# A change to a kernel

A Trainium2 kernel in raw Bass. Each change is traced through the code before it is run; then its result is given, and at the end why.

## The inputs

From the reference program:

~~~python
kernel_name = 'mk_vit_tower_cls_d1_tok_img768_r4_4b7ce9'
~~~

The reference program's inputs, by name, type and shape:

~~~text
x: float32 [64, 3, 224, 224]
cls_tok: float32 [1, 1, 192]
L0_tok_W_lin: float32 [192, 768]
L0_tok_b_lin: float32 [192]
L0_tok_cls_token: float32 [1, 192]
L0_attn_w_qkv: float32 [576, 192]
L0_attn_w_proj: float32 [192, 192]
L0_attn_b_proj: float32 [192]
L0_ffn_w_in: float32 [1024, 192]
L0_ffn_g_in: float32 [192]
L0_ffn_w_out: float32 [192, 512]
L0_ffn_g_out: float32 [512]
~~~

## The kernel

This version passes the check below. Parts that the changes do not touch are left out, as marked.

~~~python
from contextlib import ExitStack
import numpy as np
import concourse.bass as bass
from concourse import mybir
ALU = mybir.AluOpType
ACT = mybir.ActivationFunctionType
F32 = mybir.dt.float32
F32R = mybir.dt.float32r
BF16 = mybir.dt.bfloat16
AX = mybir.AxisListType
IMGS = 64
GRID = 14
PATCHES = GRID * GRID
TOKENS = PATCHES + 2
TT = TOKENS // 2
TILE = 128
TILES = IMGS * TOKENS // TILE
KDIM = 768
KC = KDIM // 128
D = 192
DC = D // 2
REST = D - 128
HEADS = 12
DH = D // HEADS
GROUPS = 3
PAIRS = HEADS // 2
QK = 2 * D
FF = 512
FC = FF // 128
# ... lines 30 to 32 left out
MAGIC = 12582912.0
BANK = 512
KEEP = 4
LATE = 1
# ... lines 37 to 40 left out
TBUF = 4
# ... lines 42 to 44 left out
VSLOT = 3
VRING = 6
VHEAD = 2 * DH
VROW = HEADS * VHEAD
DENS = HEADS * TOKENS // 22
QRING = 4 * TOKENS
ORING = 8 * TILE
def first_image(i):
    return TILE * i // TOKENS
def final_image(i):
    return (TILE * i + TILE - 1) // TOKENS
def final_tile(b):
    return (TOKENS * b + TOKENS - 1) // TILE
def half_steps():
# ... lines 59 to 78 stand in the diff
    return [when.index(s)] if s in when else []
def token_runs(i):
    runs, p = [], 0
    while p < TILE:
        half, at = divmod((TILE * i + p) % TOKENS, TT)
        n = min(TILE - p, TT - at)
# ... lines 85 to 87 left out
def qk_count(i):
    return sum(32 * len(pieces(TILE * n, TILE, QRING)) for n in range(i % 2, i + 1, 2))
def beyond(i):
    return max(0, TILE * i % XPLACES + TILE - XPLACES)
def pieces(at, size, ring):
    at %= ring
    n = min(size, ring - at)
# ... lines 95 to 101 stand in the diff
    return sum(len(token_runs(n)) for n in range(i % ring, i + 1, ring))
def tab_count(i):
    return 16 * (i // TABS + 1) + (16 * (3 * len(token_runs(0)) - 1) if i % TABS == 0 else 0)
def build(nc, ins, out):
    (x_d, wlin_d, bias_d, wqkv_d, wproj_d, bproj_d, win_d, wout_d, gin_d, gout_d,
     cos_d, sin_d, ident_d, onehot_d) = ins
    out_rows = out.rearrange("a n d -> (a n) d")
    tab_d = nc.dram_tensor("joined", (2 * TOKENS, TAB), F32, kind="Internal").ap()
    rden_d = nc.dram_tensor("rden_kept", (2, 4, GROUPS * TOKENS), F32, kind="Internal").ap()
    with ExitStack() as ctx:
        def sb(name, shape, dt=F32):
            return ctx.enter_context(nc.sbuf_tensor(name, shape, dt))
        def pb(name, shape, dt=F32):
            return ctx.enter_context(nc.psum_tensor(name, shape, dt))
# ... lines 116 to 124 stand in the diff
        ident = sb("ident", [128, 128])
        identb = sb("identb", [128, 128], BF16)
        ones = sb("ones", [128, 128])
        mhalf = sb("mhalf", [128, 1])
        wabs = sb("wabs", [128, 2])
        wmean = sb("wmean", [128, 2])
        wscale = sb("wscale", [128, 2])
        wstep = sb("wstep", [128, 2])
        xp = sb("xp", [128, KC, XPLACES + TILE])
# ... lines 134 to 147 stand in the diff
        vaug = sb("vaug", [TT, VRING, 2, VROW])
        prob = sb("prob", [TT, 2, HEADS, TOKENS])
        osb = sb("osb", [128, 2, GROUPS, TOKENS])
# ... lines 151 to 155 left out
        st1 = sb("st1", [128, TBUF, 6])
        mv1 = sb("mv1", [128, TBUF, 2])
# ... lines 158 to 160 left out
        st2 = sb("st2", [128, TBUF, 6])
        mv2 = sb("mv2", [128, TBUF, 2])
        ve2 = sb("ve2", [128, TBUF])
        rstd2 = sb("rstd2", [128, TBUF])
        u = sb("u", [128, TBUF, D])
# ... lines 166 to 168 left out
        sx = sb("sx", [128, TBUF])
# ... lines 170 to 181 stand in the diff
        ss = sb("ss", [128, TBUF])
# ... lines 183 to 194 left out
        yiT = sb("yiT", [128, 2, FC, TILE], BF16)
        score = pb("score", [128, 4, BANK])
        turn = pb("turn", [128, 4, BANK])
        turnb = turn[:, :, :].bitcast(BF16)
# ... lines 199 to 203 left out
        weights_ready = sem("weights_ready")
        wsum_ready = sem("wsum_ready")
# ... lines 206 to 214 left out
        h_ready = sem("h_ready")
        stats1 = sem("stats1")
        norm1 = sem("norm1")
# ... lines 218 to 224 stand in the diff
        qkT_cleared = sem("qkT_cleared")
# ... lines 226 to 232 stand in the diff
        nmaxT_copied = sem("nmaxT_copied")
# ... lines 234 to 240 stand in the diff
        o_copied = sem("o_copied")
# ... lines 242 to 249 left out
        h2_ready = sem("h2_ready")
        stats2 = sem("stats2")
# ... lines 252 to 260 left out
        xiT_copied = sem("xiT_copied")
        ffin_ready = sem("ffin_ready")
        tanh_ready = sem("tanh_ready")
        ag_ready = sem("ag_ready")
        y_ready = sem("y_ready")
# ... lines 266 to 272 left out
        yiT_copied = sem("yiT_copied")
# ... lines 274 to 282 stand in the diff
        def _(sp):
            def load(b):
                if b >= XSLOT:
                    sp.wait_ge(embedded, final_tile(b - XSLOT) + 1)
# ... lines 287 to 313 left out
            def place_v(i):
                sp.wait_ge(v_copied, i + 1)
                over = (TILE * (i + 1) - 1) // TOKENS - VRING
# ... lines 317 to 322 left out
            def place_qk(i):
# ... lines 324 to 326 left out
                over = (TILE * (i + 1) - 1 - QRING) // TOKENS
# ... lines 328 to 333 left out
            def place_o(b):
# ... lines 335 to 347 left out
            def place_rec(b):
# ... lines 349 to 356 left out
            def place_max(b):
                sp.wait_ge(nmaxT_copied, b + 1)
                place = TOKENS * b % QRING
# ... lines 360 to 362 left out
            def store(i):
                sp.wait_ge(out_ready, i + 1)
                if i >= TBUF:
                    sp.wait_ge(stored[i % TBUF], 16 * (i // TBUF))
                sp.dma_start(out_rows[TILE * i:TILE * (i + 1), :], h[:, i % HRING, :]).then_inc(stored[i % TBUF], 16)
# ... lines 368 to 374 left out
                load_tab(i)
# ... lines 376 to 418 stand in the diff
                if score_freed[0] is not None:
                    pe.wait_ge(*score_freed[0])
                score_freed[0] = (freed, count)
# ... lines 422 to 433 stand in the diff
                if i == 0:
# ... lines 435 to 437 left out
                for b in range(first_image(i), final_image(i) + 1):
                    if i > 0:
# ... lines 440 to 446 stand in the diff
                        pe.wait_ge(loaded_embed, 16)
                        pe.wait_ge(x_loaded[0], 16)
                    last = pe.matmul(turn[:, k, 0:D], xp[:, c, place:place + TILE], wlin[:, c, :],
                                     start=(c == 0), stop=(c == KC - 1))
                last.then_inc(embedded, 1)
            def transpose_xn(i):
# ... lines 453 to 480 stand in the diff
                    for r in range(4):
                        rows = slice(32 * r, 32 * r + 31)
                        last = pe.matmul(score[0:TT, r, t * TOKENS:(t + 1) * TOKENS],
                                         qkTr[rows, g, place + t * TT:place + (t + 1) * TT],
                                         qkTr[rows, GROUPS + g, place:place + TOKENS], start=True, stop=True)
# ... lines 486 to 492 stand in the diff
            def exp_scores(n):
                b, g = divmod(n, GROUPS)
                pe.wait_ge(nmax_placed[b % 2], 16 * GROUPS * (b // 2 + 1))
                take_score(exp_done, n + 1)
                place = TOKENS * b % QRING
                for t in range(2):
                    for r in range(4):
                        rows = slice(32 * r, 32 * r + 32)
                        last = pe.matmul(score[0:TT, r, t * TOKENS:(t + 1) * TOKENS],
# ... lines 502 to 520 stand in the diff
                        last = pe.matmul(turn[32 * r:32 * r + 32, k, 0:TOKENS], vaug[:, b % VRING, t, VHEAD * hd:VHEAD * hd + VHEAD],
                                         prob[:, t, hd, :], start=(t == 0), stop=(t == 1), skip_group_check=True)
# ... lines 523 to 529 stand in the diff
                    .then_inc(proj_ready, 1)
            def transpose_xr(i):
# ... lines 532 to 555 stand in the diff
                last.then_inc(yiT_ready, 1)
            def ffn_out(i):
# ... lines 558 to 564 stand in the diff
                last.then_inc(ffout_ready, 1)
            pe.wait_ge(setup_pool, SETUP_POOL)
            pe.wait_ge(setup_dve, 1)
# ... lines 568 to 625 stand in the diff
                    act.wait_ge(qk_placed[i % 2], qk_count(i - 2))
                act.activation(qkd[:, i % 2, :, :], turn[:, bank_of["qkT", i], 0:QK].rearrange("p (g n) -> p g n", g=GROUPS),
                               ACT.Copy).then_inc(qkT_copied, 1)
            def copy_maxT(b):
                act.wait_ge(nmaxT_ready, b + 1)
                if b >= 2:
                    act.wait_ge(nmax_placed[b % 2], 16 * GROUPS * (b // 2))
                act.activation(nmaxT[:, b % 2, :], turn[0:HEADS, bank_of["nmaxT", b], 0:TOKENS], ACT.Copy).then_inc(nmaxT_copied, 1)
            def exps(n):
                b, g = divmod(n, GROUPS)
                act.wait_ge(st_ready, n + 1)
                if b >= 1:
                    act.wait_ge(pv_ready, n - GROUPS + 1)
                act.activation(prob[:, :, 4 * g:4 * g + 4, :].rearrange("p t r n -> p r t n"),
# ... lines 640 to 650 stand in the diff
                if b >= 2:
                    act.wait_ge(den_placed[b % 2], 16 * (b // 2))
                    act.wait_ge(num_placed[b % 2], 32 * (b // 2))
                act.activation(osb[:, b % 2, g, :], turn[:, bank_of["pv", n], 0:TOKENS], ACT.Copy).then_inc(o_copied, 1)
            def copy_xiT(i):
# ... lines 656 to 662 stand in the diff
                act.wait_ge(qx, 4 * i + 4)
                if i >= 2:
                    act.wait_ge(ag_ready, i - 1)
                act.activation(th[:, i % 2, :], turn[:, bank_of["ffin", i] + 1, :], ACT.Tanh, scale=fxh[:, i % TBUF:i % TBUF + 1])\
                    .then_inc(tanh_ready, 1)
            def sum_squares(i):
                act.wait_ge(y_ready, i + 1)
                if i >= 1:
                    act.wait_ge(ss_ready, i)
                act.activation(junk[:, :], y[:, i % 2, :], ACT.Square, accum_out=ss[:, i % TBUF:i % TBUF + 1])\
                    .then_inc(ss_ready, 1)
            def round_x(i):
                act.wait_ge(qx, 4 * i + 4)
                if i >= 1:
                    act.wait_ge(xi_ready, i)
                act.activation(xr[:, :], u[:, i % TBUF, :], ACT.Copy, scale=sx[:, i % TBUF:i % TBUF + 1],
                               bias=MAGIC).then_inc(xr_ready, 1)
            def even_x(i):
                act.wait_ge(xr_ready, i + 1)
                if i >= 2:
                    act.wait_ge(xiT_ready, i - 1)
                act.activation(xi[:, i % 2, :], xr[:, :], ACT.Copy, bias=-MAGIC).then_inc(xi_ready, 1)
            def even_y(i):
                act.wait_ge(yr_ready, i + 1)
                if i >= 2:
                    act.wait_ge(yiT_ready, i - 1)
                act.activation(yi[:, i % 2, :], yr[:, :], ACT.Copy, bias=-MAGIC).then_inc(yi_ready, 1)
            def round_y(i):
                act.wait_ge(qy, 4 * i + 4)
                if i >= 1:
                    act.wait_ge(yi_ready, i)
                act.activation(yr[:, :], yg[:, i % 2, :], ACT.Copy, scale=sy[:, i % TBUF:i % TBUF + 1],
                               bias=MAGIC).then_inc(yr_ready, 1)
            def copy_yiT(i):
                act.wait_ge(yiT_ready, i + 1)
                if i >= 2:
                    act.wait_ge(ffout_ready, i - 1)
                act.activation(yiT[:, i % 2, :, :], turnb[:, bank_of["yiT", i], 0:FF].rearrange("p (c n) -> p c n", c=FC),
                               ACT.Copy).then_inc(yiT_copied, 1)
            act.dma_start(wlin[:, 0:KC // 2, :], wlin_d[:, 0:KC // 2, :]).then_inc(begun_embed, 16)
            act.dma_start(wlin[:, KC // 2:KC, :], wlin_d[:, KC // 2:KC, :]).then_inc(loaded_embed, 16)
            for copy in range(2):
                rows = tab_d[copy * TOKENS:(copy + 1) * TOKENS, :].rearrange("(h a) c -> a h c", h=2)
# ... lines 706 to 716 stand in the diff
                    act.dma_start(t[TT:128, :], d[0:128 - TT, :]).then_inc(loaded_ffn, 16)
            act.wait_ge(setup_pool, SETUP_POOL)
# ... lines 719 to 767 stand in the diff
            def scale_weights():
                dve.wait_ge(wsum_ready, 2)
                dve.tensor_scalar(wmean[:, 0:1], turn[:, bank_of["win"], 0:1], 1.0 / (2 * FF * D), EPS_Q, ALU.mult,
                                  ALU.max).then_inc(weights_ready, 1)
                dve.tensor_scalar(wmean[:, 1:2], turn[:, bank_of["wout"], 0:1], 1.0 / (FF * D), EPS_Q, ALU.mult,
                                  ALU.max).then_inc(weights_ready, 1)
                dve.wait_ge(weights_ready, 2)
                dve.reciprocal(wscale[:, :], wmean[:, :]).then_inc(setup_dve, 1)
# ... lines 776 to 782 stand in the diff
                dve.tensor_scalar(win[:, :, :], win[:, :, :], MAGIC + 1.0, MAGIC - 1.0, ALU.min, ALU.max)\
                    .then_inc(setup_dve, 1)
                dve.wait_ge(setup_dve, 8)
                dve.tensor_scalar(winq[:, :, :], win[:, :, :], MAGIC, None, ALU.subtract).then_inc(weights_ready, 1)
            def round_wout():
                dve.tensor_scalar(wout[:, :, :], wout[:, :, :], wscale[:, 1:2], MAGIC, ALU.mult, ALU.add)\
# ... lines 789 to 794 left out
            def add_bias(i):
                dve.wait_ge(embedded, i + 1)
                dve.wait_ge(tab_loaded[i % TABS], tab_count(i))
                if i >= HRING:
                    dve.wait_ge(stored[i % TBUF], 16 * ((i - HRING) // TBUF + 1))
                dve.tensor_tensor(h[:, i % HRING, :], turn[:, bank_of["embed", i], 0:D], tab[:, i % TABS, 0:D], ALU.add).then_inc(h_ready, 1)
            def stats(i, entered, st, mv, done):
                dve.wait_ge(entered, i + 1)
                dve.bn_stats(st[:, i % TBUF, :], h[:, i % HRING, :]).then_inc(done, 1)
                dve.wait_ge(done, 2 * i + 1)
                dve.bn_aggr(mv[:, i % TBUF, :], st[:, i % TBUF, :]).then_inc(done, 1)
            def row_max(n):
# ... lines 807 to 813 left out
            def invert(b):
                dve.wait_ge(den_placed[b % 2], 16 * (b // 2 + 1))
                if b >= 2:
                    dve.wait_ge(rden_stored[b % 2], 16 * (b // 2))
                dve.reciprocal(rden[:, b % 2, :], den[:, b % 2, :]).then_inc(rden_ready, 1)
            def normalise(b):
                dve.wait_ge(num_placed[b % 2], 32 * (b // 2 + 1))
                dve.wait_ge(rec_placed[b % 2], 48 * (b // 2 + 1))
                over = (TOKENS * (b + 1) - 1 - ORING) // TILE
# ... lines 823 to 827 left out
            def residual(i):
                dve.wait_ge(proj_ready, i + 1)
                dve.tensor_tensor(h[:, i % HRING, :], turn[:, bank_of["proj", i], 0:D], h[:, i % HRING, :], ALU.add).then_inc(h2_ready, 1)
            def gain_x(i):
# ... lines 832 to 838 left out
                dve.tensor_reduce(amax[:, i % TBUF:i % TBUF + 1], u[:, i % TBUF, :], AX.X, ALU.max,
                                  apply_absolute_value=True).then_inc(amax_ready, 1)
# ... lines 841 to 855 left out
            def gated(i):
                dve.wait_ge(tanh_ready, i + 1)
                dve.scalar_tensor_tensor(out=ag[:, i % 2, :], in0=th[:, i % 2, :], scalar=1.0, in1=turn[:, bank_of["ffin", i] + 1, :],
                                         op0=ALU.add, op1=ALU.mult).then_inc(ag_ready, 1)
# ... lines 860 to 863 left out
                dve.tensor_tensor(y[:, i % 2, :], ag[:, i % 2, :], turn[:, bank_of["ffin", i], :], ALU.mult).then_inc(y_ready, 1)
            def max_y(i):
                dve.wait_ge(yg_ready, i + 1)
                dve.tensor_reduce(amaxy[:, i % TBUF:i % TBUF + 1], yg[:, i % 2, :], AX.X, ALU.max,
                                  apply_absolute_value=True).then_inc(amaxy_ready, 1)
            def quant_y(i):
                dve.wait_ge(amaxy_ready, i + 1)
                dve.wait_ge(norm3, 5 * i + 5)
                quant_scalars(i, qy, amaxy, kap3, ay, ry, sy, fy, wstep[:, 1:2])
            def finish(i):
                dve.wait_ge(ffout_ready, i + 1)
                dve.wait_ge(qy, 4 * i + 4)
                dve.scalar_tensor_tensor(out=h[:, i % HRING, :], in0=turn[:, bank_of["ffout", i], 0:D],
                                         scalar=fy[:, i % FBUF:i % FBUF + 1], in1=h[:, i % HRING, :],
                                         op0=ALU.mult, op1=ALU.add).then_inc(out_ready, 1)
# ... lines 879 to 883 left out
            dve.memset(qkT[:, 0:GROUPS, :], 0.0).then_inc(qkT_cleared, 1)
            dve.memset(qkT[:, GROUPS:2 * GROUPS, :], 1.0).then_inc(qkT_cleared, 1)
            for s in range(-1, STEPS):
                if s == SUM_STEP:
                    sum_weights()
                if s == SUM_STEP + 1:
                    scale_weights()
                if s == SUM_STEP + 2:
# ... lines 892 to 929 stand in the diff
            pool.memset(mhalf[:, :], -0.5).then_inc(setup_pool, 1)
            pool.wait_ge(setup_pool, SETUP_POOL)
            def norm_x(i):
                c = slice(i % TBUF, i % TBUF + 1)
                pool.wait_ge(stats1, 2 * i + 2)
                pool.tensor_scalar(ve1[:, c], mv1[:, i % TBUF, 1:2], LN_EPS, None, ALU.add).then_inc(norm1, 1)
                pool.tensor_scalar(nm1[:, c], mv1[:, i % TBUF, 0:1], -1.0, None, ALU.mult).then_inc(norm1, 1)
# ... lines 937 to 943 left out
            def rotate(i):
# ... lines 945 to 951 left out
                src = qk[:, i % 2, :].rearrange("p (h e f) -> p h e f", e=DH // 2, f=2)
                pool.tensor_tensor(ropec[:, :].rearrange("p (h e f) -> p h e f", e=DH // 2, f=2), src, cos, ALU.mult)\
                    .then_inc(rope_parts, 1)
                pool.tensor_tensor(ropes[:, :].rearrange("p (h e f) -> p h e f", e=DH // 2, f=2), src[:, :, :, ::-1],
                                   sin, ALU.mult).then_inc(rope_parts, 1)
                pool.wait_ge(rope_parts, 2 * i + 2)
# ... lines 958 to 970 stand in the diff
                pool.tensor_scalar(ve2[:, c], mv2[:, i % TBUF, 1:2], 1.0 + NORM_EPS, LN_EPS * NORM_EPS,
                                   ALU.mult, ALU.add).then_inc(norm2, 1)
                pool.wait_ge(norm2, 2 * i + 1)
                pool.tensor_tensor(rstd2[:, c], ve2[:, c], mhalf[:, :], ALU.pow).then_inc(norm2, 1)
            def gain_y(i):
                pool.wait_ge(y_ready, i + 1)
                if i >= 2:
                    pool.wait_ge(yr_ready, i - 1)
                pool.tensor_tensor(yg[:, i % 2, :], y[:, i % 2, :], gout[:, :], ALU.mult).then_inc(yg_ready, 1)
            def norm_y(i):
                c = slice(i % TBUF, i % TBUF + 1)
                pool.wait_ge(qx, 4 * i + 4)
                pool.tensor_scalar(kap[:, c], fxh[:, c], fxh[:, c], 2.0, ALU.mult, ALU.mult).then_inc(norm3, 1)
                pool.wait_ge(norm3, 5 * i + 1)
                pool.wait_ge(ss_ready, i + 1)
                pool.tensor_scalar(vsq[:, c], ss[:, c], kap[:, c], kap[:, c], ALU.mult, ALU.mult).then_inc(norm3, 1)
                pool.wait_ge(norm3, 5 * i + 2)
                pool.tensor_scalar(vmean[:, c], vsq[:, c], 1.0 / FF, NORM_EPS, ALU.mult, ALU.add).then_inc(norm3, 1)
                pool.wait_ge(norm3, 5 * i + 3)
                pool.tensor_tensor(vpow[:, c], vmean[:, c], mhalf[:, :], ALU.pow).then_inc(norm3, 1)
# ... lines 991 to 1008 stand in the diff
    freq = np.repeat(freq, 2, axis=-1)
# ... lines 1010 to 1056 left out
~~~

## The check

Each version is built for the chip and then run in the instruction-level simulator with its race detector on. The run must end, and the outputs must be finite and agree with the reference within bounds. A version can fail by a data race, a semaphore race, a deadlock, NaN or inf, wrong values, a read of memory that it has not written, or a refusal by the build. The simulator fills memory that was never written with NaN and refuses most reads of bytes that still belong to an earlier tile. The race detector takes semaphore waits and drains, with what follows from them, as order. Queue order serves between TensorE's matmuls and transposes, except in the row-tile case below; on another engine it does not order a compute instruction's write after an earlier compute instruction's read, whatever the distance. It also counts as data races, when nothing orders them, two engines on one PSUM bank and 32-partition quadrant, reads included; two matmuls from different row tiles of one tiling mode into one bank and quadrant; and two Pool instructions in which different Q7 cores both read or both write the same 16 partitions, the cores being counted from each operand's start partition. A wait on an engine's compute instruction covers its earlier compute instructions. Most reads of SBUF or PSUM bytes last written under another tensor's name are refused, padding included.

## Change 1, to the kernel above

~~~diff
--- before.py
+++ after.py
@@ -59,20 +59,20 @@
     top, turn, soft, out = [], [], [], []
     for b in range(IMGS):
         for g in range(GROUPS):
-            top.append(max(top[-1] + 1 if top else 0, 2 * (final_tile(b) + 4) + 2))
+            top.append(max(top[-1] + 1 if top else 0, 2 * final_tile(b) + 6))
         turn.append(top[-1])
         for g in range(GROUPS):
             soft.append(max(soft[-1] + 1 if soft else 0, turn[-1] + 2))
-        out.append(soft[-1] + 7)
+        out.append(soft[-1] + 4)
     return top, turn, soft, out
 MAX_AT, NMAX_AT, EXP_AT, OUT_AT = half_steps()
 def projection_steps():
     steps = []
     for i in range(TILES):
-        steps.append(max(steps[-1] + 1 if steps else 0, (OUT_AT[final_image(i)] + -1) // 2))
+        steps.append(max(steps[-1] + 1 if steps else 0, (OUT_AT[final_image(i)] + 2) // 2))
     return steps
 PROJ_AT = projection_steps()
-STEPS = PROJ_AT[-1] + 9
+STEPS = PROJ_AT[-1] + 5
 def tile_at(s):
     return [s] if 0 <= s < TILES else []
 def at(when, s):
@@ -95,7 +95,6 @@
     return [(at, 0, n)] + ([(0, n, size - n)] if n < size else [])
 def copies(stretches, size, ring):
     return np.cumsum([len(pieces(size * n, size, ring)) for n in range(stretches)]).tolist()
-Q_COPIES = copies(TILES, TILE, QRING)
 O_COPIES = copies(IMGS, TOKENS, ORING)
 MARGINS = np.cumsum([beyond(i) > 2 for i in range(TILES)]).tolist()
 def runs_loaded(i, ring):
@@ -116,9 +115,9 @@
         def sem(name):
             return ctx.enter_context(nc.semaphore(name))
         wlin = sb("wlin", [128, KC, D])
-        wqkv = sb("wqkv", [DC, 2, 3 * D])
+        wqkv = sb("wqkv", [128, 3, 3 * DC])
         wproj = sb("wproj", [128, 2, D])
-        winq = sb("winq", [DC, 2, 2 * FF], BF16)
+        winq = sb("winq", [128, 3, FF], BF16)
         woutq = sb("woutq", [128, FC, D], BF16)
         gin = sb("gin", [128, D])
         gout = sb("gout", [128, FF])
@@ -134,14 +133,14 @@
         tab = sb("tab", [128, TABS, TAB])
         h = sb("h", [128, HRING, D])
         xn = sb("xn", [128, 2, D])
-        xT = sb("xT", [DC, 2, 2, TILE])
+        xT = sb("xT", [128, 2, 2, TILE])
         qk = sb("qk", [128, 2, QK])
         ropec = sb("ropec", [128, QK])
         ropes = sb("ropes", [128, QK])
         qkp = sb("qkp", [128, 2, QK])
         qkd = sb("qkd", [128, 2, GROUPS, TILE])
         qkT = sb("qkT", [128, 2 * GROUPS, QRING])
-        qkTr = sb("qkTr", [128, 2 * GROUPS, QRING], F32R)
+        qkTr = qkT[:, :, :].bitcast(F32R)
         nmax = sb("nmax", [TT, 2, 2, HEADS])
         nmaxT = sb("nmaxT", [HEADS, 2, TOKENS])
         vt = sb("vt", [128, VSLOT, VROW])
@@ -170,12 +169,12 @@
         fxh = sb("fxh", [128, TBUF])
         xr = sb("xr", [128, D])
         xi = sb("xi", [128, 2, D], BF16)
-        xiT = sb("xiT", [DC, TBUF, 2, TILE], BF16)
+        xiT = sb("xiT", [128, TBUF, 2, TILE], BF16)
         early = sb("early", [128, 3, 2 * FF])
         th = early[:, 0, :].rearrange("p (a f) -> p a f", a=2)
         ag = early[:, 1, :].rearrange("p (a f) -> p a f", a=2)
         y = early[:, 2, :].rearrange("p (a f) -> p a f", a=2)
-        win = early[0:DC, 0:2, :]
+        win = early[:, 0:2, :].rearrange("p a f -> p (a f)")[:, 0:3 * FF].rearrange("p (k f) -> p k f", k=3)
         wout = early[:, 2, 0:FC * D].rearrange("p (c d) -> p c d", c=FC)
         junk = sb("junk", [128, FF])
         yg = sb("yg", [128, 2, FF])
@@ -218,7 +217,7 @@
         xn_ready = sem("xn_ready")
         xnT_ready = sem("xnT_ready")
         xT_copied = sem("xT_copied")
-        qk_ready = sem("qk_ready")
+        qkv_ready = sem("qkv_ready")
         qk_copied = sem("qk_copied")
         rope_parts = sem("rope_parts")
         rope_done = sem("rope_done")
@@ -226,7 +225,6 @@
         qkT_ready = sem("qkT_ready")
         qkT_copied = sem("qkT_copied")
         qk_placed = [sem(f"qk_placed{p}") for p in range(2)]
-        qkT_rounded = sem("qkT_rounded")
         maxin_ready = sem("maxin_ready")
         max_done = sem("max_done")
         nmaxT_ready = sem("nmaxT_ready")
@@ -234,7 +232,6 @@
         nmax_placed = [sem(f"nmax_placed{p}") for p in range(2)]
         st_ready = sem("st_ready")
         exp_done = sem("exp_done")
-        v_ready = sem("v_ready")
         v_copied = sem("v_copied")
         v_placed = [sem(f"v_placed{p}") for p in range(VSLOT)]
         pv_ready = sem("pv_ready")
@@ -274,9 +271,9 @@
         ffout_ready = sem("ffout_ready")
         out_ready = sem("out_ready")
         SETUP_POOL = 2
-        ATTN_LOADS = 16 * 6
-        FFN_LOADS = 16 * 6
-        SUM_STEP = 7
+        ATTN_LOADS = 16 * 11
+        FFN_LOADS = 16 * 11
+        SUM_STEP = 5
         bank_of = {}
         block = ctx.enter_context(nc.Block())
         @block.sync
@@ -376,43 +373,43 @@
             load(2)
             load(XSLOT)
             for s in range(-1, STEPS):
-                for b in at(OUT_AT, 2 * s + 5):
-                    place_o(b)
                 for b in at(NMAX_AT, 2 * s - 1):
                     place_max(b)
-                for b in at(OUT_AT, 2 * s + 4):
+                for i in at(PROJ_AT, s - 4):
+                    store(i)
+                for i in tile_at(s - 2):
+                    place_v(i)
+                for b in at(OUT_AT, 2 * s + 2):
                     place_o(b)
-                for i in tile_at(s - 4):
-                    place_qk(i)
                 for b in at(OUT_AT, 2 * s + 3):
-                    place_rec(b)
-                for i in tile_at(s - 4):
-                    place_v(i)
+                    place_o(b)
                 for b in at(NMAX_AT, 2 * s):
                     place_max(b)
-                for b in at(OUT_AT, 2 * s + 5):
+                for b in at(OUT_AT, 2 * s + 2):
                     keep_rden(b)
-                for b in at(OUT_AT, 2 * s + 4):
+                for b in at(OUT_AT, 2 * s + 3):
                     keep_rden(b)
-                for i in tile_at(s + 1):
+                for i in tile_at(s - 2):
+                    place_qk(i)
+                for i in tile_at(s + 3):
                     prepare(i)
-                for i in at(PROJ_AT, s - 7):
-                    store(i)
-                for b in at(OUT_AT, 2 * s + 4):
+                for b in at(OUT_AT, 2 * s + 2):
+                    place_rec(b)
+                for b in at(OUT_AT, 2 * s + 3):
                     place_rec(b)
             for p in range(TBUF):
                 sp.wait_ge(stored[p], 16 * len(range(p, TILES, TBUF)))
         @block.tensor
         def _(pe):
             last_turn = [0] * 4
-            freed_by = [None] * 4
-            def take(use, size, freed, count):
-                k = min(range(5 - size), key=lambda n: (max(last_turn[n:n + size]), sum(last_turn[n:n + size])))
+            freed_by = [{}] * 4
+            def take(use, size, freed, count, kept=0):
+                k = min(range(0, 4, size), key=lambda n: (max(last_turn[n:n + size]), sum(last_turn[n:n + size])))
                 for n in range(k, k + size):
-                    if freed_by[n] is not None:
-                        pe.wait_ge(*freed_by[n])
-                    freed_by[n] = (freed, count) if freed else None
-                    last_turn[n] = len(bank_of) + 1
+                    for copied in freed_by[n]:
+                        pe.wait_ge(copied, freed_by[n][copied])
+                    freed_by[n] = {copied: count for copied in freed}
+                    last_turn[n] = len(bank_of) + 1 + kept
                 bank_of[use] = k
                 return k
             def take_score(freed, count):
@@ -422,12 +419,12 @@
             score_freed = [None]
             def weight_sums():
                 pe.wait_ge(setup_dve, 3)
-                k = take("win", 1, weights_ready, 1)
-                pe.matmul(turn[:, k, 0:1], ones[0:DC, :], wabs[0:DC, 0:1], start=True, stop=True).then_inc(wsum_ready, 1)
-                k = take("wout", 1, weights_ready, 2)
+                k = take("win", 1, (weights_ready,), 1)
+                pe.matmul(turn[:, k, 0:1], ones[:, :], wabs[:, 0:1], start=True, stop=True).then_inc(wsum_ready, 1)
+                k = take("wout", 1, (weights_ready,), 2)
                 pe.matmul(turn[:, k, 0:1], ones[:, :], wabs[:, 1:2], start=True, stop=True).then_inc(wsum_ready, 1)
             def keep_busy(s):
-                k = take(("idle", s), 1, None, 0)
+                k = take(("idle", s), 1, (), 0)
                 for c in range(KEEP):
                     pe.matmul(turn[:, k, 0:D], ident[:, :], wlin[:, c, :], start=True, stop=True)
             def embed(i):
@@ -440,7 +437,7 @@
                         pe.wait_ge(x_loaded[b % XSLOT], 16 * (b // XSLOT + 1))
                 if beyond(i) > TOKENS - PATCHES:
                     pe.wait_ge(margin_loaded, 16 * MARGINS[i])
-                k = take(("embed", i), 1, h_ready, i + 1)
+                k = take(("embed", i), 1, (h_ready,), i + 1)
                 place = TILE * i % XPLACES
                 for c in range(KC):
                     if i == 0 and c == KC // 2:
@@ -453,28 +450,32 @@
                 if i == 0:
                     pe.wait_ge(loaded_attn, ATTN_LOADS)
                 pe.wait_ge(xn_ready, i + 1)
-                k = take(("xnT", i), 1, xT_copied, i + 1)
+                k = take(("xnT", i), 1, (xT_copied,), i + 1)
                 for c in range(2):
-                    last = pe.transpose(turn[0:DC, k, c * TILE:(c + 1) * TILE], xn[:, i % 2, c * DC:(c + 1) * DC],
+                    last = pe.transpose(turn[:, k, c * TILE:(c + 1) * TILE], xn[:, i % 2, c * REST:c * REST + 128],
                                         ident[:, :])
                 last.then_inc(xnT_ready, 1)
-            def project_qk(i):
+            def project_qkv(i):
                 pe.wait_ge(xT_copied, i + 1)
-                k = take(("qk", i), 1, qk_copied, i + 1)
-                for c in range(2):
-                    last = pe.matmul(turn[:, k, 0:QK], xT[:, i % 2, c, :], wqkv[:, c, 0:QK],
-                                     start=(c == 0), stop=(c == 1))
-                last.then_inc(qk_ready, 1)
+                k = take(("qkv", i), 2, (qk_copied, v_copied), i + 1)
+                for half in range(2):
+                    pe.matmul(turn[:, k + half, 0:3 * DC], xT[:, i % 2, half, :], wqkv[:, half, :], start=True, stop=False)
+            def rest_of_qkv(i):
+                k = bank_of["qkv", i]
+                pe.matmul(turn[:, k, 0:3 * DC], xT[REST:128, i % 2, 1, :], wqkv[REST:128, 2, :], start=False, stop=True)
+                pe.matmul(turn[:, k + 1, 0:3 * DC], xT[0:REST, i % 2, 0, :], wqkv[0:REST, 2, :], start=False, stop=True)\
+                    .then_inc(qkv_ready, 1)
             def transpose_qk(i):
                 pe.wait_ge(rope_done, i + 1)
-                k = take(("qkT", i), 1, qkT_copied, i + 1)
+                k = take(("qkT", i), 1, (qkT_copied,), i + 1)
                 for c in range(GROUPS):
                     last = pe.transpose(turn[:, k, c * TILE:(c + 1) * TILE], qkp[:, i % 2, c * 128:(c + 1) * 128],
                                         ident[:, :])
                 last.then_inc(qkT_ready, 1)
             def max_scores(n):
                 b, g = divmod(n, GROUPS)
-                pe.wait_ge(qkT_rounded, Q_COPIES[final_tile(b)])
+                for i in range(max(final_tile(b) - 1, 0), final_tile(b) + 1):
+                    pe.wait_ge(qk_placed[i % 2], qk_count(i))
                 take_score(max_done, n + 1)
                 place = TOKENS * b % QRING
                 for t in range(2):
@@ -486,7 +487,7 @@
                 last.then_inc(maxin_ready, 1)
             def transpose_max(b):
                 pe.wait_ge(max_done, 3 * b + 3)
-                k = take(("nmaxT", b), 1, nmaxT_copied, b + 1)
+                k = take(("nmaxT", b), 1, (nmaxT_copied,), b + 1)
                 for t in range(2):
                     last = pe.transpose(turn[0:HEADS, k, t * TT:(t + 1) * TT], nmax[:, b % 2, t, :], ident[0:TT, 0:TT])
                 last.then_inc(nmaxT_ready, 1)
@@ -502,19 +503,12 @@
                                          qkT[rows, GROUPS + g, place + t * TT:place + (t + 1) * TT],
                                          qkT[rows, g, place:place + TOKENS], start=True, stop=True)
                 last.then_inc(st_ready, 1)
-            def project_v(i):
-                pe.wait_ge(xT_copied, i + 1)
-                k = take(("v", i), 1, v_copied, i + 1)
-                for c in range(2):
-                    last = pe.matmul(turn[:, k, 0:D], xT[:, i % 2, c, :], wqkv[:, c, QK:3 * D],
-                                     start=(c == 0), stop=(c == 1))
-                last.then_inc(v_ready, 1)
             def weigh_values(n):
                 b, g = divmod(n, GROUPS)
                 pe.wait_ge(exp_done, n + 1)
                 for i in range(TOKENS * b // TILE, final_tile(b) + 1):
                     pe.wait_ge(v_placed[i % VSLOT], 16 * runs_loaded(i, VSLOT))
-                k = take(("pv", n), 1, o_copied, n + 1)
+                k = take(("pv", n), 1, (o_copied,), n + 1)
                 for t in range(2):
                     for r in range(4):
                         hd = 4 * g + r
@@ -523,7 +517,7 @@
                 last.then_inc(pv_ready, 1)
             def project_out(i):
                 pe.wait_ge(onT_ready, O_COPIES[final_image(i)])
-                k = take(("proj", i), 1, h2_ready, i + 1)
+                k = take(("proj", i), 1, (h2_ready,), i + 1)
                 place = TILE * i % ORING
                 pe.matmul(turn[:, k, 0:D], onT[:, 0, place:place + TILE], wproj[:, 0, :], start=True, stop=False)
                 pe.matmul(turn[:, k, 0:D], onT[0:REST + 1, 1, place:place + TILE], wproj[0:REST + 1, 1, :], start=False, stop=True)\
@@ -532,24 +526,26 @@
                 if i == 0:
                     pe.wait_ge(ident_ready, 1)
                 pe.wait_ge(xi_ready, i + 1)
-                k = take(("xiT", i), 1, xiT_copied, i + 1)
+                k = take(("xiT", i), 1, (xiT_copied,), i + 1)
                 for c in range(2):
-                    last = pe.transpose(turnb[0:DC, k, c * TILE:(c + 1) * TILE], xi[:, i % 2, c * DC:(c + 1) * DC],
+                    last = pe.transpose(turnb[:, k, c * TILE:(c + 1) * TILE], xi[:, i % 2, c * REST:c * REST + 128],
                                         identb[:, :])
                 last.then_inc(xiT_ready, 1)
             def ffn_in(i):
                 if i == 0:
                     pe.wait_ge(weights_ready, 4)
                 pe.wait_ge(xiT_copied, i + 1)
-                k = take(("ffin", i), 2, y_ready, i + 1)
+                k = take(("ffin", i), 2, (y_ready,), i + 1, kept=4)
                 for half in range(2):
-                    for c in range(2):
-                        last = pe.matmul(turn[:, k + half, :], xiT[:, i % TBUF, c, :],
-                                         winq[:, c, half * FF:(half + 1) * FF], start=(c == 0), stop=(c == 1))
-                last.then_inc(ffin_ready, 1)
+                    pe.matmul(turn[:, k + half, :], xiT[:, i % TBUF, half, :], winq[:, half, :], start=True, stop=False)
+            def rest_of_ffn_in(i):
+                k = bank_of["ffin", i]
+                pe.matmul(turn[:, k, :], xiT[REST:128, i % TBUF, 1, :], winq[REST:128, 2, :], start=False, stop=True)
+                pe.matmul(turn[:, k + 1, :], xiT[0:REST, i % TBUF, 0, :], winq[0:REST, 2, :], start=False, stop=True)\
+                    .then_inc(ffin_ready, 1)
             def transpose_yr(i):
                 pe.wait_ge(yi_ready, i + 1)
-                k = take(("yiT", i), 1, yiT_copied, i + 1)
+                k = take(("yiT", i), 1, (yiT_copied,), i + 1)
                 for c in range(FC):
                     last = pe.transpose(turnb[:, k, c * TILE:(c + 1) * TILE], yi[:, i % 2, c * 128:(c + 1) * 128],
                                         identb[:, :])
@@ -558,7 +554,7 @@
                 if i == 0:
                     pe.wait_ge(weights_ready, 4)
                 pe.wait_ge(yiT_copied, i + 1)
-                k = take(("ffout", i), 1, out_ready, i + 1)
+                k = take(("ffout", i), 1, (out_ready,), i + 1)
                 for c in range(FC):
                     last = pe.matmul(turn[:, k, 0:D], yiT[:, i % 2, c, :], woutq[:, c, :],
                                      start=(c == 0), stop=(c == FC - 1))
@@ -568,58 +564,60 @@
             for s in range(-1, STEPS):
                 if s == SUM_STEP + 1:
                     weight_sums()
-                for i in tile_at(s - 3):
-                    project_qk(i)
-                for i in tile_at(s - 4):
-                    transpose_qk(i)
                 for n in at(MAX_AT, 2 * s):
                     max_scores(n)
                 for n in at(EXP_AT, 2 * s - 2):
                     weigh_values(n)
-                for i in at(PROJ_AT, s - 2):
-                    ffn_in(i)
                 for n in at(EXP_AT, 2 * s - 1):
                     weigh_values(n)
+                for i in at(PROJ_AT, s):
+                    project_out(i)
+                for i in at(PROJ_AT, s - 3):
+                    transpose_yr(i)
+                for i in tile_at(s - 1):
+                    transpose_xn(i)
                 for n in at(EXP_AT, 2 * s):
                     exp_scores(n)
-                for i in at(PROJ_AT, s):
-                    project_out(i)
-                for i in tile_at(s - 3):
-                    project_v(i)
-                for i in tile_at(s - 2):
-                    transpose_xn(i)
                 for b in at(NMAX_AT, 2 * s):
                     transpose_max(b)
+                for i in tile_at(s):
+                    embed(i)
+                for i in tile_at(s - 2):
+                    transpose_qk(i)
                 for n in at(MAX_AT, 2 * s + 1):
                     max_scores(n)
-                for i in tile_at(s):
-                    embed(i)
-                for i in at(PROJ_AT, s - 7):
-                    ffn_out(i)
-                if s >= TILES + LATE:
-                    keep_busy(s)
                 for i in at(PROJ_AT, s - 1):
-                    transpose_xr(i)
-                for i in at(PROJ_AT, s - 5):
-                    transpose_yr(i)
+                    ffn_in(i)
+                for i in tile_at(s - 1):
+                    project_qkv(i)
+                for i in at(PROJ_AT, s - 1):
+                    rest_of_ffn_in(i)
+                for i in tile_at(s - 1):
+                    rest_of_qkv(i)
                 for n in at(EXP_AT, 2 * s + 1):
                     exp_scores(n)
                 for b in at(NMAX_AT, 2 * s + 1):
                     transpose_max(b)
+                for i in at(PROJ_AT, s - 3):
+                    ffn_out(i)
+                for i in at(PROJ_AT, s):
+                    transpose_xr(i)
+                if s >= TILES + LATE:
+                    keep_busy(s)
         @block.scalar
         def _(act):
             def copy_xT(i):
                 act.wait_ge(xnT_ready, i + 1)
                 if i >= 2:
-                    act.wait_ge(qk_ready, i - 1)
-                    act.wait_ge(v_ready, i - 1)
-                act.activation(xT[:, i % 2, :, :], turn[0:DC, bank_of["xnT", i], 0:2 * TILE].rearrange("p (c n) -> p c n", c=2),
+                    act.wait_ge(qkv_ready, i - 1)
+                act.activation(xT[:, i % 2, :, :], turn[:, bank_of["xnT", i], 0:2 * TILE].rearrange("p (c n) -> p c n", c=2),
                                ACT.Copy).then_inc(xT_copied, 1)
             def copy_qk(i):
-                act.wait_ge(qk_ready, i + 1)
+                act.wait_ge(qkv_ready, i + 1)
                 if i >= 2:
                     act.wait_ge(rope_parts, 2 * (i - 1))
-                act.activation(qk[:, i % 2, :], turn[:, bank_of["qk", i], 0:QK], ACT.Copy).then_inc(qk_copied, 1)
+                act.activation(qk[:, i % 2, :].rearrange("p (a h c) -> p h a c", a=2, h=2),
+                               turn[:, bank_of["qkv", i]:bank_of["qkv", i] + 2, 0:D].rearrange("p h (a c) -> p h a c", a=2), ACT.Copy).then_inc(qk_copied, 1)
             def copy_qkT(i):
                 act.wait_ge(qkT_ready, i + 1)
                 if i >= 2:
@@ -640,11 +638,11 @@
                                score[0:TT, :, 0:2 * TOKENS].rearrange("p r (t n) -> p r t n", t=2), ACT.Exp,
                                scale=DH ** -0.5).then_inc(exp_done, 1)
             def copy_v(i):
-                act.wait_ge(v_ready, i + 1)
+                act.wait_ge(qkv_ready, i + 1)
                 if i >= VSLOT:
                     act.wait_ge(v_placed[i % VSLOT], 16 * runs_loaded(i - VSLOT, VSLOT))
-                act.activation(vt[:, i % VSLOT, 0:VROW:2],
-                               turn[:, bank_of["v", i], 0:D], ACT.Copy).then_inc(v_copied, 1)
+                act.activation(vt[:, i % VSLOT, 0:VROW:2].rearrange("p (h c) -> p h c", h=2),
+                               turn[:, bank_of["qkv", i]:bank_of["qkv", i] + 2, D:3 * DC], ACT.Copy).then_inc(v_copied, 1)
             def copy_o(n):
                 b, g = divmod(n, GROUPS)
                 act.wait_ge(pv_ready, n + 1)
@@ -656,7 +654,7 @@
                 act.wait_ge(xiT_ready, i + 1)
                 if i >= TBUF:
                     act.wait_ge(ffin_ready, i - TBUF + 1)
-                act.activation(xiT[:, i % TBUF, :, :], turnb[0:DC, bank_of["xiT", i], 0:2 * TILE].rearrange("p (c n) -> p c n", c=2),
+                act.activation(xiT[:, i % TBUF, :, :], turnb[:, bank_of["xiT", i], 0:2 * TILE].rearrange("p (c n) -> p c n", c=2),
                                ACT.Copy).then_inc(xiT_copied, 1)
             def tanh_gate(i):
                 act.wait_ge(ffin_ready, i + 1)
@@ -706,11 +704,16 @@
                 act.dma_start(rows[:, :, 0:D], bias_d[:, :, :]).then_inc(tables_joined, 16)
                 act.dma_start(rows[:, :, D:D + DH], cos_d[:, :, D:D + DH]).then_inc(tables_joined, 16)
                 act.dma_start(rows[:, :, D + DH:TAB], sin_d[:, :, D:D + DH]).then_inc(tables_joined, 16)
-            for t, d in ((ident, ident_d), (wqkv, wqkv_d), (wproj[0:DC, 0, :], wproj_d[:, 0, :]), (wproj[DC:128, 0, :], wproj_d[0:128 - DC, 1, :]),
+            def stacked(into, halves):
+                a, b = halves
+                return ((into[0:DC, 0], a[:, 0]), (into[DC:128, 0], a[0:128 - DC, 1]), (into[0:DC - REST, 1], b[REST:DC, 0]),
+                        (into[DC - REST:128, 1], b[:, 1]), (into[REST:128, 2], a[DC - REST:DC, 1]), (into[0:REST, 2], b[0:REST, 0]))
+            qkv_d = wqkv_d.rearrange("r c (a h d) -> h r c a d", a=3, h=2)
+            for t, d in (*((t.rearrange("p (a d) -> p a d", a=3), d) for t, d in stacked(wqkv, qkv_d)), (ident, ident_d), (wproj[0:DC, 0, :], wproj_d[:, 0, :]), (wproj[DC:128, 0, :], wproj_d[0:128 - DC, 1, :]),
                          (wproj[0:REST, 1, :], wproj_d[128 - DC:DC, 1, :]), (wproj[REST:REST + 1, 1, :], bproj_d[0:1, :])):
                 act.dma_start(t[...], d).then_inc(loaded_attn, 16)
             def load_ffn():
-                for t, d in ((win, win_d), (wout, wout_d)):
+                for t, d in (*stacked(win, win_d.rearrange("r c (h f) -> h r c f", h=2)), (wout, wout_d)):
                     act.dma_start(t, d).then_inc(loaded_ffn, 16)
                 for t, d in ((gin, gin_d), (gout, gout_d)):
                     act.dma_start(t[0:TT, :], d).then_inc(loaded_ffn, 16)
@@ -719,49 +722,49 @@
             for s in range(-1, STEPS):
                 if s == SUM_STEP - 3:
                     load_ffn()
+                for n in at(EXP_AT, 2 * s - 2):
+                    copy_o(n)
                 for n in at(EXP_AT, 2 * s - 1):
                     copy_o(n)
+                for i in at(PROJ_AT, s - 3):
+                    copy_yiT(i)
+                for i in tile_at(s - 1):
+                    copy_xT(i)
                 for n in at(EXP_AT, 2 * s):
                     exps(n)
-                for i in at(PROJ_AT, s - 4):
-                    round_y(i)
-                for i in at(PROJ_AT, s - 1):
-                    even_x(i)
-                for i in tile_at(s - 2):
-                    copy_xT(i)
-                for i in tile_at(s - 3):
-                    copy_v(i)
                 for b in at(NMAX_AT, 2 * s):
                     copy_maxT(b)
-                for i in at(PROJ_AT, s - 4):
-                    even_y(i)
-                for i in at(PROJ_AT, s - 1):
-                    copy_xiT(i)
-                for i in at(PROJ_AT, s - 5):
-                    copy_yiT(i)
+                for i in at(PROJ_AT, s - 2):
+                    sum_squares(i)
+                for i in tile_at(s - 2):
+                    copy_qkT(i)
+                for i in at(PROJ_AT, s):
+                    round_x(i)
+                for i in at(PROJ_AT, s):
+                    even_x(i)
+                for i in at(PROJ_AT, s - 2):
+                    round_y(i)
+                for i in tile_at(s - 1):
+                    copy_qk(i)
+                for i in tile_at(s - 1):
+                    copy_v(i)
                 for n in at(EXP_AT, 2 * s + 1):
                     exps(n)
                 for b in at(NMAX_AT, 2 * s + 1):
                     copy_maxT(b)
-                for i in tile_at(s - 2):
-                    copy_qk(i)
-                for i in tile_at(s - 3):
-                    copy_qkT(i)
-                for i in at(PROJ_AT, s - 2):
-                    sum_squares(i)
-                for n in at(EXP_AT, 2 * s):
-                    copy_o(n)
+                for i in at(PROJ_AT, s):
+                    copy_xiT(i)
                 for i in at(PROJ_AT, s - 1):
                     tanh_gate(i)
-                for i in at(PROJ_AT, s):
-                    round_x(i)
+                for i in at(PROJ_AT, s - 2):
+                    even_y(i)
         @block.vector
         def _(dve):
             def sum_weights():
                 dve.wait_ge(loaded_attn, ATTN_LOADS)
                 dve.tensor_copy(identb[:, :], ident[:, :]).then_inc(ident_ready, 1)
                 dve.wait_ge(loaded_ffn, FFN_LOADS)
-                dve.tensor_reduce(wabs[0:DC, 0:1], win[:, :, :], AX.XY, ALU.add, apply_absolute_value=True)\
+                dve.tensor_reduce(wabs[:, 0:1], win[:, :, :], AX.XY, ALU.add, apply_absolute_value=True)\
                     .then_inc(setup_dve, 1)
                 dve.tensor_reduce(wabs[:, 1:2], wout[:, :, :], AX.XY, ALU.add, apply_absolute_value=True)\
                     .then_inc(setup_dve, 1)
@@ -776,7 +779,7 @@
                 dve.tensor_scalar(wstep[:, 0:1], wmean[:, 0:1], 0.5, None, ALU.mult).then_inc(setup_dve, 1)
                 dve.tensor_scalar(wstep[:, 1:2], wmean[:, 1:2], 1.0, None, ALU.mult).then_inc(setup_dve, 1)
                 dve.wait_ge(setup_dve, 6)
-                dve.tensor_scalar(win[:, :, :], win[:, :, :], wscale[0:DC, 0:1], MAGIC, ALU.mult, ALU.add)\
+                dve.tensor_scalar(win[:, :, :], win[:, :, :], wscale[:, 0:1], MAGIC, ALU.mult, ALU.add)\
                     .then_inc(setup_dve, 1)
             def round_win():
                 dve.wait_ge(setup_dve, 7)
@@ -892,38 +895,38 @@
                     round_win()
                 if s == SUM_STEP + 3:
                     round_wout()
-                for i in tile_at(s - 1):
-                    add_bias(i)
-                for i in at(PROJ_AT, s - 8):
-                    finish(i)
-                for i in at(PROJ_AT, s - 1):
-                    gain_x(i)
+                for n in at(MAX_AT, 2 * s):
+                    row_max(n)
+                for i in at(PROJ_AT, s - 2):
+                    gated(i)
+                for i in at(PROJ_AT, s):
+                    residual(i)
+                for i in at(PROJ_AT, s):
+                    stats(i, h2_ready, st2, mv2, stats2)
+                for b in at(OUT_AT, 2 * s):
+                    normalise(b)
                 for b in at(OUT_AT, 2 * s + 1):
                     normalise(b)
+                for i in at(PROJ_AT, s):
+                    gain_x(i)
+                for i in at(PROJ_AT, s - 2):
+                    max_y(i)
+                for b in at(OUT_AT, 2 * s + 2):
+                    invert(b)
                 for b in at(OUT_AT, 2 * s + 3):
                     invert(b)
-                for b in at(OUT_AT, 2 * s + 2):
-                    invert(b)
-                for i in at(PROJ_AT, s - 1):
+                for i in at(PROJ_AT, s):
                     quant_x(i)
-                for b in at(OUT_AT, 2 * s):
-                    normalise(b)
-                for n in at(MAX_AT, 2 * s):
-                    row_max(n)
-                for i in at(PROJ_AT, s - 3):
-                    max_y(i)
-                for i in at(PROJ_AT, s - 2):
-                    gated(i)
-                for i in tile_at(s - 1):
-                    stats(i, h_ready, st1, mv1, stats1)
-                for i in at(PROJ_AT, s):
-                    residual(i)
-                for i in at(PROJ_AT, s - 3):
-                    quant_y(i)
                 for n in at(MAX_AT, 2 * s + 1):
                     row_max(n)
-                for i in at(PROJ_AT, s):
-                    stats(i, h2_ready, st2, mv2, stats2)
+                for i in tile_at(s):
+                    add_bias(i)
+                for i in tile_at(s):
+                    stats(i, h_ready, st1, mv1, stats1)
+                for i in at(PROJ_AT, s - 2):
+                    quant_y(i)
+                for i in at(PROJ_AT, s - 3):
+                    finish(i)
         @block.gpsimd
         def _(pool):
             pool.memset(vt[:, :, :], 1.0).then_inc(setup_pool, 1)
@@ -958,13 +961,6 @@
                 if i >= 2:
                     pool.wait_ge(qkT_ready, i - 1)
                 pool.tensor_tensor(qkp[:, i % 2, :], ropec[:, :], ropes[:, :], ALU.add).then_inc(rope_done, 1)
-            def round_qkT(i):
-                pool.wait_ge(qk_placed[i % 2], qk_count(i))
-                over = (TILE * (i + 1) - 1 - QRING) // TOKENS
-                if over >= 0:
-                    pool.wait_ge(maxin_ready, 3 * over + 3)
-                for place, _, n in pieces(TILE * i, TILE, QRING):
-                    pool.tensor_copy(qkTr[:, :, place:place + n], qkT[:, :, place:place + n]).then_inc(qkT_rounded, 1)
             def norm_factor(i):
                 c = slice(i % TBUF, i % TBUF + 1)
                 pool.wait_ge(stats2, 2 * i + 2)
@@ -991,18 +987,16 @@
                 pool.wait_ge(norm3, 5 * i + 4)
                 pool.tensor_tensor(kap3[:, c], vpow[:, c], kap[:, c], ALU.mult).then_inc(norm3, 1)
             for s in range(-1, STEPS):
-                for i in tile_at(s - 4):
-                    round_qkT(i)
                 for i in tile_at(s - 1):
                     norm_x(i)
+                for i in tile_at(s - 2):
+                    rotate(i)
+                for i in at(PROJ_AT, s - 2):
+                    gain_y(i)
+                for i in at(PROJ_AT, s):
+                    norm_factor(i)
                 for i in at(PROJ_AT, s - 2):
                     norm_y(i)
-                for i in tile_at(s - 2):
-                    rotate(i)
-                for i in at(PROJ_AT, s - 1):
-                    gain_y(i)
-                for i in at(PROJ_AT, s + 1):
-                    norm_factor(i)
 def rope_tables():
     inv = (np.float32(1.0) / np.float32(10000.0) ** (np.arange(0, DH, 2, dtype=np.float32) / np.float32(DH)))
     freq = np.arange(TOKENS, dtype=np.float32)[:, None] * inv.astype(np.float32)[None, :]
~~~

### Trace

1. The diff, hunk by hunk:
- Schedule: MAX_AT, OUT_AT, PROJ_AT and STEPS shift; `Q_COPIES` goes.
- `wqkv` becomes [128,3,288], `winq` [128,3,512], `xT` and `xiT` 128 partitions; `qkTr` becomes a bitcast of `qkT`; `win` is a new view of `early`.
- Semaphores: `qkv_ready` replaces `qk_ready` and `v_ready`; `qkT_rounded` goes; load totals are 16*11; SUM_STEP is 5.
- SP, PE, ACT, DVE and Pool loops are reordered; `take` handles aligned pairs, several freeing semaphores and `kept`.
- QKV and FFN-in each become two full matmuls and two 64-row remainders.
- `max_scores` waits on `qk_placed`; `round_qkT` goes.
- Weight loads use `stacked`; weight sums and rounding cover 128 partitions.

2. Do the split contractions cover every channel once? REST=64, DC=96. The transposes take `xn[:, i % 2, c * REST:c * REST + 128]`: chunk 0 holds channels 0..127, chunk 1 holds 64..191. In `stacked`, slot 0 gets half a's rows 0..95, then `a[0:128 - DC, 1]`, rows 96..127. Slot 1 gets `b[REST:DC, 0]`, rows 64..95, on partitions 0..31, then rows 96..191 on 32..127. Slot 2 gets `a[32:96, 1]`, rows 128..191, on partitions 64..127, and b's rows 0..63 on 0..63. The remainder for bank k pairs `xT[REST:128, ..., 1, :]` (channels 128..191) with the former; bank k+1 pairs chunk 0's 0..63 with the latter. Each half sums all 192 channels once.

3. Do output columns keep their order? `"r c (a h d) -> h r c a d"` gives each half 96 q, 96 k and 96 v columns. `copy_qk` reads 0:192 as (a c) and writes `(a h c)`, so q half h lands at 96h and k at 192+96h. `copy_v` reads 192:288 into `0:VROW:2` as (h c), 192 elements. The pattern has three free dimensions at most, and both banks are the pair just taken. The order stands.

4. Load counts: attention has 6 pieces, `ident`, and 4 for `wproj` and its bias row: 11. FFN has 6, `wout`, and 2+2 for the gains: 11. Both match. All of `wqkv` is written: 128 partitions in each of slots 0 and 1, 64+64 in slot 2. The same holds for `win`.

5. `win` takes flat elements 0..1535 of the 2048 in `early[:,0:2,:]`; `wout` is in row 2, so no overlap. The absolute sum counts 128*512*3 = 196608 elements, which equals 2*FF*D, the divisor in `scale_weights`. `th` and `ag` later overwrite `win`, but only after `ffn_in` waits `weights_ready` 4.

6. Does `qkTr` as a view race with `place_max`, which writes maxima into `qkT`? `max_scores` uses `slice(32 * r, 32 * r + 31)`, 31 rows, which excludes partition 32r+31, kept for the maxima; `exp_scores` uses all 32. The two therefore touch separate partitions, provided `place_max` targets row 31; its DMA line is left out. The reads are ordered after data by `qk_placed` at the last two tiles, one per parity, and each parity count covers earlier tiles of that parity. `copy_qkT(i)` waits `qk_placed` for i-2, so increments of two tiles of a parity are not in flight together. Ring reuse: `exp_scores` of an image follows its `max_scores` on PE, so a completion wait on the former covers the latter. The body of `place_qk` is left out. Removing rounding affects only the stabilising maximum, not the score sent to the exponential.

7. F32R by bitcast: neither a printed line nor a tool message refuses an F32R view of unrounded fp32, and the Trainium skill does not say that a matmul operand must come from a rounding write. This remains a build risk, as does unpacking an access pattern in `a, b = halves`.

8. PSUM. `range(0, 4, size)` gives pairs 0-1 or 2-3. Suppose `ffn_in` comes when `bank_of` has L entries: its pair is marked L+5. `project_qkv` follows, takes the other pair and marks it L+2. Then nmaxT takes one bank of it (L+3), ffout the other (L+4), xiT the first again. None waits for `y_ready` of the pair still open. `qkv` is freed by both `qk_copied` and `v_copied`, each at i+1, so neither copy can be overtaken. In the tail, without qkv, nmaxT, ffout, xiT and idle get L+2..L+5 on the other pair; also clear.

9. Row tiles: remainders at rows 64..127 go to bank k, rows 0..63 to bank k+1, so two different row tiles of the 64-row mode do not meet in one bank of one use. The full-height matmul before each is another tiling mode. The PSUM page of the Trainium skill says matmuls complete in program order, so `start=False` adds onto set bits and the last increment covers both. Start partitions 64 and 0 are legal.

10. Waits at the start: final_tile(0)=1, so MAX_AT = 8,9,10, EXP 12,13,14, OUT 18, PROJ_AT[0]=(18+2)//2=10. Weights: loads at step 2, sums 5, scale 6, rounding to step 8; FFN starts at 11. `setup_dve` reaches 3 before PE's step 6 sums.

11. A middle step s. Scores need final_tile ≤ s-3; `place_qk(s-3)` ran at SP step s-1. `exp_scores` follows NMAX by two half steps, after `place_max`. OUT=2s+2: last weighing is EXP 2s-2, early in PE step s, copied first by ACT, placed by SP, inverted by DVE, placed again at SP's end, normalised in step s+1, projected in s+2. `round_y(s-2)` waits DVE's `quant_y`, behind `row_max(2s+1)` and `add_bias(s)`; PE reaches both with only `exps(2s)`, earlier in ACT. No cycle appears.

12. `prepare(s + 3)` replaces `prepare(s + 1)`. First trip: s=-1 now prepares tile 2 rather than 0. Whether 0 and 1 are covered depends on the left-out prologue, of which `load_tab(i)` shows; TABS is also left out. If TABS were 4, the natural wait would be for `rotate(s-1)`, which needs `copy_qk(s-1)` of ACT step s, and does not need the `place_rec` behind it. The deciding lines are left out.

13. Tail: the last `store` is PROJ+4, and STEPS=PROJ_AT[-1]+5 reaches it. SBUF shrinks by 19008 bytes for `qkTr`.

14. Weighing: no certain fault emerges. The riskiest new access is PE's F32R read of `qkT` beside the maxima, closed by the 31-row slice and the `qk_placed` waits. Residual risk lies in the build's view of the bitcast and in the hidden table prologue. The forecast is a pass.

Verdict before the run: it passes the check (chance of passing: 69 in 100).

### Result

The version passed the check.

## Why change 1 passed

A near version deadlocked:

~~~text
DeadlockException: Deadlock detected!
simulate(): machine quiescent with 9 timeline(s) still parked — deadlock:
  Core 0: PE waits for ACT, ACT waits for PE.
  Core 0: PE is stuck at I-4134 (Matmult, kernel.py:531): nmaxT_copied (Sem144) is 8 and must be >= 9. ACT I-15299 (Activation, kernel.py:631) would add 1, but comes 3 instructions after I-15295, where ACT is stuck; 55 more instructions would add to it.
  Core 0: ACT is stuck at I-15295 (EventSemaphore, just before kernel.py:657): xiT_ready (Sem177) is 6 and must be >= 7. PE I-4135 (Matmult, kernel.py:531) would add 1, but comes 1 instruction after I-4134, where PE is stuck; 92 more instructions would add to it.
[cut]
~~~

From that version to this one:

~~~diff
--- before.py
+++ after.py
@@ -751,8 +751,8 @@
                 for n in at(EXP_AT, 2 * s + 1):
                     exps(n)
+                for b in at(NMAX_AT, 2 * s + 1):
+                    copy_maxT(b)
                 for i in at(PROJ_AT, s):
                     copy_xiT(i)
-                for b in at(NMAX_AT, 2 * s + 1):
-                    copy_maxT(b)
                 for i in at(PROJ_AT, s - 1):
                     tanh_gate(i)
~~~

The near version breaks at one PSUM bank shared by `transpose_max` and `transpose_xr`. With `ffin` marked L+5 and `qkv` L+2, `nmaxT` takes one qkv bank (L+3), `ffout` the other (L+4), and `xiT` the nmaxT bank again. `take(("xiT", i), ...)` therefore makes PE wait on `nmaxT_copied` before the transpose that feeds `copy_xiT`. ACT must run `copy_maxT` first. The passing ACT loop does: `for b in at(NMAX_AT, 2 * s + 1): copy_maxT(b)` stands before `copy_xiT(i)`.

The near version swapped those two. By the schedule NMAX_AT[8] is 35 and PROJ_AT[6] is 17, so both fall in step s = 17. The message shows this meeting: PE is stuck at I-4134 on `nmaxT_copied` 8, needing 9 (image 8). ACT is stuck at I-15295 on `xiT_ready` 6, needing 7 (tile 6). The `copy_maxT` it needs, I-15299, is 3 instructions behind on the same queue, and I-4135 is behind I-4134. Each engine waits for what the other has queued behind its own wait.

The deciding rule comes from the code and the message: an in-order engine's copy that frees a bank must precede any wait on what that bank's next user produces. The Trainium skill states that ScalarE queues are strict FIFO.

On a chip. No chip run of this version is shown, and a pass in the simulator leaves that open.

The trace in hindsight. The forecast was right, but the deciding check was missing. Step 8 found the reuse ("xiT the first again") and tested it only for `y_ready`; it never set `copy_maxT` against `copy_xiT` in ACT, and step 11's "No cycle appears" did not cover that pair.

One false statement, step 11: "PE reaches both with only exps(2s), earlier in ACT". Before `max_scores(2s+1)` PE also takes single banks for pv, proj, yiT, xnT, nmaxT, embed and qkT when scheduled, so with four banks it also waits on ACT's other copies, such as `o_copied` and, where `qkT` reuses the bank of `yiT`, `yiT_copied`; those stand earlier in ACT too.

Step 12 rested on left-out lines and a guessed TABS; step 6 on `place_max`'s left-out DMA line. The pass settles for this check step 7's F32R doubt and the `prepare` prologue.

To carry over. When PE's bank allocation or an engine's issue order changes, simulate which bank each use reuses, then check that the copy freeing it stands on its engine's queue ahead of any wait on the new user's result.
